# A change to a kernel

A Trainium2 kernel in raw Bass. Each change is traced through the code before it is run; then its result is given, and at the end why.

## The inputs

From the reference program:

~~~python
kernel_name = 'mk_decoder_preln_d2_seqx_r8_2e7b72'
~~~

The reference program's inputs, by name, type and shape:

~~~text
x: float32 [128, 64, 128]
ctx_1024: float32 [128, 64, 128]
mask_BxSxS2_ff0: float32 [128, 64, 64]
L0_attn_Wq: float32 [128, 1024]
L0_attn_Wkv: float32 [128, 128]
L0_attn_Wout: float32 [1024, 128]
L0_attn_bout: float32 [128]
L0_attn_rel_emb: float32 [32, 16]
L0_xattn_Wq: float32 [128, 128]
L0_xattn_bq: float32 [128]
L0_xattn_Wk: float32 [128, 128]
L0_xattn_bk: float32 [128]
L0_xattn_Wv: float32 [128, 128]
L0_xattn_bv: float32 [128]
L0_xattn_Wo: float32 [128, 128]
L0_xattn_bo: float32 [128]
L0_ffn_clip_x: float32 [1]
L0_ffn_clip_down: float32 [1]
L0_ffn_w_gate: float32 [352, 128]
L0_ffn_w_up: float32 [352, 128]
L0_ffn_w_down: float32 [128, 352]
L1_attn_norm1_w: float32 [128]
L1_attn_norm2_w: float32 [128]
L1_attn_g_wq: float32 [128, 128]
L1_attn_g_kv_down: float32 [128, 32]
L1_attn_g_k_up: float32 [32, 32]
L1_attn_g_v_up: float32 [32, 32]
L1_attn_g_wo: float32 [128, 128]
L1_attn_l_wq: float32 [128, 128]
L1_attn_l_wk: float32 [128, 32]
L1_attn_l_wv: float32 [128, 32]
L1_attn_l_wo: float32 [128, 128]
L1_xattn_Wq: float32 [128, 1024]
L1_xattn_bq: float32 [1024]
L1_xattn_Wk: float32 [128, 1024]
L1_xattn_bk: float32 [1024]
L1_xattn_Wv: float32 [128, 1024]
L1_xattn_bv: float32 [1024]
L1_xattn_Wo: float32 [1024, 128]
L1_xattn_bo: float32 [128]
L1_ffn_weight: float32 [128, 128]
L1_ffn_aux_weight1: float32 [128, 128]
L1_ffn_aux_weight2: float32 [128, 128]
L1_ffn_bias: float32 [128]
~~~

## The kernel

This version passes the check below. Parts that the changes do not touch are left out, as marked.

~~~python
from contextlib import ExitStack
import numpy as np
import concourse.bass as bass
from concourse import mybir
F32 = mybir.dt.float32
BF16 = mybir.dt.bfloat16
ALU = mybir.AluOpType
ACT = mybir.ActivationFunctionType
AX = mybir.AxisListType
P = 128
D = 128
S = 64
HEADS = 16
DH = 64
HD = 8
# ... lines 16 to 18 left out
FCH = [(0, 128), (128, 128), (256, 96)]
GROUP = 4
QMAX = 127.0
MAGIC = 12582912.0
# ... lines 23 to 26 left out
CONSTS = {}
def constants():
    cols, at = [], 0
# ... lines 30 to 57 left out
    return np.concatenate(cols, axis=1)
constants()
CW = sum(w for _, _, w in CONSTS.values())
def after(eng, sem, t, back=0, per=1):
    if isinstance(t, int) and t - back < 0:
        return
    eng.wait_ge(sem, (t - back + 1) * per)
def gate(k, eng):
    eng.sem_inc(k["gates"], 1)
# ... lines 67 to 70 left out
def skewed(eng, n, pieces, unroll=2):
    deepest = max(lag for lag, _ in pieces)
    start = min(-(-(deepest + 4) // unroll) * unroll, n)
    def step(u, parity):
        for lag, piece in pieces:
            t = u - lag
            if not isinstance(t, int) or 0 <= t < n:
                piece(t, (parity - lag) % unroll)
    for u in range(start):
        step(u, u % unroll)
    if start < n:
        with eng.Fori(start // unroll, n // unroll) as i:
            for m in range(unroll):
                step(i * unroll + m, m)
    for u in range(n, n + deepest):
        step(u, u % unroll)
def tile_of(tensor, t):
    return tensor[:, t * D:(t + 1) * D] if isinstance(t, int) else tensor[:, bass.ds(t * D, D)]
# ... lines 89 to 94 left out
    at, rows, width = CONSTS[name]
    return k["constant"][0:rows, at:at + width]
def allocator(nc, ctx, prefix):
    def sb(name, shape, dt=F32):
        return ctx.enter_context(nc.sbuf_tensor(f"{prefix}_{name}", shape, dt))
    def ps(name, dt=F32):
        return ctx.enter_context(nc.psum_tensor(f"{prefix}_{name}", [P, 2048 // (4 if dt == F32 else 2)], dt))
    def sem(name):
        handle = ctx.enter_context(nc.semaphore(f"{prefix}_{name}"))
        USED.add(handle.num)
        return handle
# ... lines 106 to 110 left out
        def _(pool):
            numbers = sorted(USED)
            first = 0
            for n in range(1, len(numbers) + 1):
                if n == len(numbers) or numbers[n] != numbers[n - 1] + 1:
                    pool.sem_clear(range(numbers[first], numbers[n - 1] + 1))
                    first = n
# ... lines 118 to 123 left out
    sb, _, _ = allocator(k["nc"], res, "late")
# ... lines 125 to 136 left out
    for to, frm in parts:
        sp.dma_start(to, frm, allow_slow_non_contiguous=True).then_inc(loaded, 16)
# ... lines 139 to 141 left out
    sb, _, _ = allocator(nc, res, "w")
    k["constant"] = sb("constant", [P, CW])
    k["X"] = sb("x", [P, k["NT"] * D])
    k["H"] = sb("h", [P, k["NT"] * D])
# ... lines 146 to 175 left out
        sb, ps, sem = allocator(nc, ctx, "prep")
# ... lines 177 to 197 left out
        loaded, cleared, tposed, tcopied = sem("loaded"), sem("cleared"), sem("transposed"), sem("transposes_copied")
# ... lines 199 to 252 left out
            def _(sp):
                sp.dma_start(*loads[0]).then_inc(first_loaded, 16)
                for to, frm in loads[2::2]:
                    sp.dma_start(to, frm, allow_slow_non_contiguous=True).then_inc(loaded, 16)
                for c0 in range(0, k["NT"], 8):
                    n = min(8, k["NT"] - c0)
                    sp.dma_start(k["X"][:, c0 * D:(c0 + n) * D].rearrange("p (t d) -> p t d", d=D),
                                 dr["x"].rearrange("(t p) d -> p t d", p=P)[:, c0:c0 + n, :]).then_inc(x_loaded, 16)
                sp.wait_ge(loaded, 16 * (len(loads) - 2))
                sp.wait_ge(x_loaded, 16 * -(-k["NT"] // 8))
            @block.scalar
            def _(act):
                act.dma_start(*loads[1]).then_inc(first_loaded, 16)
                for to, frm in loads[3::2]:
                    act.dma_start(to, frm, allow_slow_non_contiguous=True).then_inc(loaded, 16)
            @block.gpsimd
            def _(pool):
                pool.memset(k["ones"][:, :], 1.0).then_inc(cleared, 1)
                pool.memset(k["neg_half"][:, :], -0.5).then_inc(cleared, 1)
                pool.memset(k["eps_ln"][:, :], EPS_LN).then_inc(cleared, 1)
                pool.memset(k["eps_rms"][:, :], EPS_RMS).then_inc(cleared, 1)
                pool.memset(k["eps_qk"][:, :], HD * EPS_RMS).then_inc(cleared, 1)
                pool.memset(fmax[:, :], 1.0).then_inc(cleared, 1)
                pool.memset(k["f_sg"][:, :], 0.0).then_inc(cleared, 1)
                pool.memset(k["f_su"][:, :], 0.0).then_inc(cleared, 1)
# ... lines 278 to 379 left out
    sb, ps, sem = allocator(nc, ctx, prefix + "n")
# ... lines 381 to 395 left out
    pool.tensor_tensor(norm["rstd"][:, s:s + 1], norm["ve"][:, s:s + 1], k["neg_half"][:, 0:1], ALU.pow).then_inc(norm["rstd_done"], 1)
# ... lines 397 to 401 left out
def wide_attention(k, cross):
    nc, NT, X = k["nc"], k["NT"], k["X"]
# ... lines 404 to 407 left out
    scale = float(DH) ** -0.5
    with ExitStack() as ctx:
        sb, ps, sem = allocator(nc, ctx, name)
# ... lines 411 to 433 left out
        q_psum, q_done, k_done, v_psum, v_done = sem("q_psum"), sem("q"), sem("k"), sem("v_psum"), sem("v")
# ... lines 435 to 437 left out
        y_psum, xb_done, x_done = sem("y_psum"), sem("x_plus_bias"), sem("x")
        with nc.Block() as block:
            if cross:
                @block.sync
                def _(sp):
                    def load(t, s):
                        after(sp, cT_psum, t, 2)
                        src = k["dram"]["ctx_1024"]
                        src = src[t * P:(t + 1) * P, :] if isinstance(t, int) else src[bass.ds(t * P, P), :]
                        sp.dma_start(cx[:, s, :], src).then_inc(ctx_in[s], 16)
                    skewed(sp, NT, [(0, load)])
            @block.tensor
            def _(pe):
# ... lines 451 to 509 left out
                def attend(t, s):
# ... lines 511 to 514 left out
                    for b in range(2):
                        after(pe, o_done, t, 1, per=2)
                        pe.wait_ge(p_done, t * 2 + b + 1)
                        if cross:
                            for n in range(8):
                                for e in range(2):
                                    last = pe.matmul(oo[b][e * 64:e * 64 + 64, n * S:(n + 1) * S], vz[:, s, b, n, e, :],
                                                     pt[:, s, b, n * S:(n + 1) * S], start=True, stop=True)
                        else:
                            last = pe.matmul(oo[b][:, :], vz[:, s, b, 0, :, :].rearrange("p a b -> p (a b)"),
                                             pt[:, s, b, :], start=True, stop=True)
                        last.then_inc(o_psum, 1)
                def output(t, s):
                    after(pe, o_done, t, per=2)
                    after(pe, x_done, t, 1)
                    for n in range(8):
                        last = pe.matmul(yy[:, 0:D], oT[:, s, n, :, :].rearrange("p a b -> p (a b)"), wo[:, n, :],
# ... lines 532 to 541 left out
            def _(act):
# ... lines 543 to 554 left out
                def keys(t, s):
                    after(act, s_psum, t, 2, per=2)
                    for b in range(2):
                        act.wait_ge(k_psum, t * 2 + b + 1)
                        for c in range(4):
                            ch = 4 * b + c
                            act.activation(kT[:, s, ch, :], pp[b][:, c * P:(c + 1) * P], ACT.Identity,
                                           bias=k["x_bk"][:, ch:ch + 1]).then_inc(k_done, 1)
# ... lines 563 to 578 left out
                def turned(t, s):
# ... lines 580 to 586 left out
                def exponent(t, s):
                    after(act, shifted, t, per=2)
                    act.activation(sc[:, s, :, :, :], sc[:, s, :, :, :], ACT.Exp,
                                   scale=scale if cross else 1.0).then_inc(exp_done, 1)
# ... lines 591 to 604 left out
            def _(dve):
                def measure(t, s):
                    norm_measure(k, norm, dve, tile_of(X, t), t, s)
                def apply(t, s):
                    norm_apply(norm, dve, tile_of(X, t), t, s)
                def queries(t, s):
                    after(dve, s_psum, t, 2, per=2)
                    for b in range(2):
                        dve.wait_ge(q_psum, t * 2 + b + 1)
                        for half in range(2):
                            r = slice(half * 64, half * 64 + 64)
                            for seq in range(2):
                                last = dve.tensor_tensor(qz[r, s, 4 * b:4 * b + 4, seq, half * 64:half * 64 + 64],
# ... lines 618 to 658 left out
            def _(pool):
                def rsqrt(t, s):
                    norm_rsqrt(k, norm, pool, t, s)
                def normalise(t, s):
                    after(pool, inv_done, t)
                    v = sc[:, s, :, :, :].rearrange("p b c j -> p (b c) j")
                    pool.tensor_tensor(v, v, bcast(rs[:, s, :], 2, S), ALU.mult).then_inc(prob_done, 1)
                skewed(pool, NT, [(0, rsqrt), (3, normalise)])
def narrow_cross_attention(k):
    nc, NT, X = k["nc"], k["NT"], k["X"]
    ident = const(k, "ident")
    heads = const(k, "head_of_row")
    scale = float(HD) ** -0.5
    VW = HD + 1
    with ExitStack() as ctx:
        sb, ps, sem = allocator(nc, ctx, "ca")
# ... lines 675 to 695 left out
        zeroed, one = sem("zeroed"), sem("ones")
        cT_psum, cT_done, q_psum, q_done, k_done, kz_done = (sem("cT_psum"), sem("cT"), sem("qk_psum"), sem("q"),
# ... lines 698 to 702 left out
        oT_psum, oT_done, y_psum, xb_done, x_done = (sem("outT_psum"), sem("outT"), sem("y_psum"),
                                                     sem("x_plus_bias"), sem("x"))
        with nc.Block() as block:
            @block.sync
            def _(sp):
                def load(t, s):
                    at = slice(t * P, (t + 1) * P) if isinstance(t, int) else bass.ds(t * P, P)
                    after(sp, cT_psum, t, 2)
                    sp.dma_start(cx[:, s, :], k["dram"]["ctx_1024"][at, :]).then_inc(ctx_in[s], 16)
                    after(sp, biased, t, 2, per=2)
                    sp.dma_start(mask[:, s, :], k["dram"]["mask"][at, :]).then_inc(mask_in[s], 16)
                skewed(sp, NT, [(0, load)])
            @block.tensor
            def _(pe):
                def turn(t, s):
# ... lines 718 to 721 left out
                    pe.transpose(misc[:, 0:P], norm["xn"][:, s, :], ident).then_inc(norm["xT_psum"], 1)
                    pe.transpose(misc[:, P:2 * P], cx[:, s, :], ident).then_inc(cT_psum, 1)
                def project(t, s):
                    after(pe, norm["xT_done"], t)
                    after(pe, cT_done, t)
                    after(pe, q_done, t, 1, per=4)
                    after(pe, k_done, t, 1, per=4)
                    for g in range(2):
                        pe.matmul(misc2[:, g * P:(g + 1) * P], k["c_wq"][:, g, :, :].rearrange("p a b -> p (a b)"), norm["xT"][:, s, :],
                                  start=True, stop=True)
                    for g in range(2):
                        last = pe.matmul(misc2[:, (2 + g) * P:(3 + g) * P], k["c_wk"][:, g, :, :].rearrange("p a b -> p (a b)"),
                                         cT[:, s, :], start=True, stop=True)
                    last.then_inc(q_psum, 1)
                def project_values(t, s):
                    pe.wait_ge(cT_done, min(t + 2, NT) if isinstance(t, int) else t + 2)
                    after(pe, v_done, t, 1, per=4)
                    pe.matmul(misc[:, 2 * P:3 * P], cT[:, s, :], k["c_wv"][:, :], start=True, stop=True).then_inc(v_psum, 1)
                def scores(t, s):
                    after(pe, q_done, t, per=4)
# ... lines 742 to 746 left out
                def turn_probs(t, s):
                    after(pe, exp_done, t)
                    for b in range(2):
                        after(pe, p_done, t, 1, per=2)
                        for n in range(4):
                            h = 8 * b + 2 * n
                            last = pe.transpose(pp[b][:, n * P:(n + 1) * P],
                                                sc[:, s, h:h + 2, :].rearrange("p a b -> p (a b)"), ident)
                        last.then_inc(p_psum, 1)
                def attend(t, s):
# ... lines 757 to 759 left out
                    for n in range(8):
                        for b in range(2):
                            r = slice(b * 64, b * 64 + 64)
                            last = pe.matmul(av[r, n * 2 * VW:(n + 1) * 2 * VW], pt[:, s, n, r],
                                             vz[:, s, n, b, :, :].rearrange("p e d -> p (e d)"), start=True, stop=True)
                    last.then_inc(a_psum, 1)
                def turn_out(t, s):
                    after(pe, o_done, t)
                    after(pe, x_done, t, 1)
                    pe.transpose(yy[:, 0:P], o[:, s, :, :].rearrange("p h d -> p (h d)"), ident).then_inc(oT_psum, 1)
                def output(t, s):
                    after(pe, oT_done, t)
                    pe.matmul(yy[:, P:2 * P], oT[:, s, :], k["c_wo"][:, :], start=True, stop=True).then_inc(y_psum, 1)
                pe.wait_ge(zeroed, 3)
                pe.wait_ge(one, 2)
                skewed(pe, NT, [(6, turn_out), (5, turn_probs), (6, output), (2, project), (3, project_values), (5, attend),
                                (3, scores), (1, turn)])
            @block.scalar
            def _(act):
                def turned(t, s):
                    after(act, cT_psum, t)
                    after(act, v_psum, t, 2)
                    act.activation(norm["xT"][:, s, :], misc[:, 0:P], ACT.Copy).then_inc(norm["xT_done"], 1)
                    act.activation(cT[:, s, :], misc[:, P:2 * P], ACT.Copy).then_inc(cT_done, 1)
                def values(t, s):
                    after(act, v_psum, t)
                    after(act, a_psum, t, 2)
                    for b in range(2):
                        for e in range(2):
                            act.activation(vz[e * 64:e * 64 + 64, s, :, b, e, 0:HD],
                                           misc[b * 64:b * 64 + 64, 2 * P:3 * P].rearrange("p (n e d) -> p n e d", n=8, e=2)[:, :, e, :],
                                           ACT.Copy).then_inc(v_done, 1)
# ... lines 792 to 794 left out
                def probsT(t, s):
                    after(act, a_psum, t, 2)
                    for b in range(2):
                        act.wait_ge(p_psum, t * 2 + b + 1)
                        act.activation(pt[:, s, 4 * b:4 * b + 4, :].rearrange("p a b -> p (a b)"), pp[b][:, :], ACT.Copy).then_inc(p_done, 1)
                def outT(t, s):
                    after(act, oT_psum, t)
                    act.activation(oT[:, s, :], yy[:, 0:P], ACT.Copy).then_inc(oT_done, 1)
                def queries_keys(t, s):
# ... lines 804 to 807 left out
                    for b in range(2):
                        r = slice(b * 64, b * 64 + 64)
                        for g in range(2):
                            act.activation(kt[r, s, g, :], v[r, 1, g, b, :], ACT.Identity, bias=k["c_bk"][r, g:g + 1]).then_inc(k_done, 1)
                    for b in range(2):
                        r = slice(b * 64, b * 64 + 64)
                        for g in range(2):
                            act.activation(qz[r, s, g, b * S:b * S + S], v[r, 0, g, b, :], ACT.Identity, bias=k["c_bq"][r, g:g + 1]).then_inc(q_done, 1)
                act.wait_ge(zeroed, 3)
                act.wait_ge(one, 2)
                skewed(act, NT, [(6, outT), (5, probsT), (2, queries_keys), (3, values), (4, exponent), (1, turned)])
            @block.vector
            def _(dve):
                def measure(t, s):
                    norm_measure(k, norm, dve, tile_of(X, t), t, s)
                def apply(t, s):
                    norm_apply(norm, dve, tile_of(X, t), t, s)
                def softmax(t, s):
                    landed(dve, mask_in, t, s)
                    after(dve, p_psum, t, 2, per=2)
                    for g in range(2):
                        dve.wait_ge(s_psum, t * 2 + g + 1)
                        dve.scalar_tensor_tensor(out=sc[:, s, 8 * g:8 * g + 8, :], in0=ss[g][:, :].rearrange("p (h j) -> p h j", j=S),
                                                 scalar=scale, in1=bcast(mask[:, s, :], 1, 8),
                                                 op0=ALU.mult, op1=ALU.add).then_inc(biased, 1)
                    after(dve, biased, t, per=2)
                    dve.tensor_reduce(mx[:, s, :], sc[:, s, :, :], AX.X, ALU.max).then_inc(max_done, 1)
                    after(dve, max_done, t)
                    dve.tensor_tensor(sc[:, s, :, :], sc[:, s, :, :], bcast(mx[:, s, :], 2, S), ALU.subtract).then_inc(shifted, 1)
                def normalise(t, s):
# ... lines 838 to 842 left out
                    dve.tensor_tensor(o[:, s, :, :], v[:, :, 0:HD], bcast(rs[:, s, :], 2, HD), ALU.mult).then_inc(o_done, 1)
                def residual(t, s):
                    after(dve, y_psum, t)
                    after(dve, xb_done, t)
                    dve.tensor_tensor(tile_of(X, t), yy[:, P:2 * P], xb[:, s, :], ALU.add).then_inc(x_done, 1)
                def copy_x(t, s):
                    dve.tensor_tensor(xb[:, s, :], tile_of(X, t), k["c_row"][:, :], ALU.add).then_inc(xb_done, 1)
                dve.memset(qz[:, :, :, :], 0.0).then_inc(zeroed, 1)
                dve.memset(vz[:, :, :, :, :, :], 0.0).then_inc(zeroed, 1)
                dve.memset(kz[:, :, :, :, :], 0.0).then_inc(zeroed, 1)
                dve.wait_ge(zeroed, 3)
                for e in range(2):
                    v = vz[e * 64:e * 64 + 64, :, :, :, e, HD].rearrange("p s n b -> p (s n) b")
                    dve.memset(v, 1.0).then_inc(one, 1)
                skewed(dve, NT, [(4, softmax), (6, residual), (0, measure), (1, apply), (5, copy_x), (5, normalise)])
            @block.gpsimd
            def _(pool):
                def rsqrt(t, s):
                    norm_rsqrt(k, norm, pool, t, s)
                def blocks(t, s):
                    after(pool, k_done, t, per=4)
                    after(pool, s_psum, t, 2, per=2)
                    for g in range(2):
                        pool.tensor_tensor(kz[:, s, g, :, :], bcast(kt[:, s, g, :], 1, 8), bcast(heads, 2, S), ALU.mult).then_inc(kz_done, 1)
                pool.wait_ge(zeroed, 3)
                skewed(pool, NT, [(0, rsqrt), (2, blocks)])
def ffn(k):
    nc, NT, X, H = k["nc"], k["NT"], k["X"], k["H"]
    ident = const(k, "ident")
    NG = NT // GROUP
    GW = GROUP * P
    with ExitStack() as ctx:
# ... lines 875 to 881 stand in the diff
        sact = sb("sact", [P, 2])
        sinv = sb("sinv", [P, 2])
        sgate = sb("sgate", [P, 3])
        sup = sb("sup", [P, 3])
        sdown = sb("sdown", [P, D])
        scales = [sem(f"scales{n}") for n in range(2)]
        stats_done, mv_done, ve_done, rstd_done, normed = sem("stats"), sem("mean_var"), sem("var_eps"), sem("rstd"), sem("normed")
        stats, mv = sb("stats", [P, 2, GROUP, 6]), sb("mv", [P, 2, GROUP, 2])
        ve, rstd = sb("ve", [P, 2, GROUP]), sb("rstd", [P, 2, GROUP])
        def scale_steps(dve, n, top_ready):
            dve.wait_ge(top_ready, 1)
            dve.tensor_scalar(sig[:, n:n + 1], sig[:, n:n + 1], 1.0, None, ALU.add).then_inc(scales[n], 1)
            dve.wait_ge(scales[n], 1)
            dve.reciprocal(sig[:, n:n + 1], sig[:, n:n + 1]).then_inc(scales[n], 1)
            dve.wait_ge(scales[n], 2)
            dve.scalar_tensor_tensor(out=sact[:, n:n + 1], in0=sig[:, n:n + 1], scalar=1.0 / QMAX, in1=alltop[:, n:n + 1],
# ... lines 898 to 909 stand in the diff
                    for n in range(GROUP):
                        dve.bn_stats(stats[:, s, n, :], tile_of(X, g * GROUP + n)).then_inc(stats_done, 1)
                def mean_variance(g, s):
                    after(dve, stats_done, g, per=GROUP)
                    after(dve, normed, g, 2, per=GROUP)
# ... lines 915 to 930 stand in the diff
                dve.tensor_scalar(sgate[:, :], k["f_sg"][:, :], sact[:, 0:1], None, ALU.mult)
                dve.tensor_scalar(sup[:, :], k["f_su"][:, :], sact[:, 0:1], None, ALU.mult)
            @block.gpsimd
            def _(pool):
                def rsqrt(g, s):
                    after(pool, mv_done, g, per=GROUP)
                    pool.tensor_tensor(ve[:, s, :], mv[:, s, :, 1], bcast(k["eps_ln"][:, 0], 1, GROUP), ALU.add).then_inc(ve_done, 1)
# ... lines 938 to 945 stand in the diff
            xr = sb2("xr", [P, 2, GW])
            xq = sb2("xq", [P, 2, GW], BF16)
            xqT = sb2("xqT", [P, 2, GW], BF16)
            sil = sb2("sil", [P, 3, GW])
# ... lines 950 to 956 stand in the diff
                return tensor[:, g * GW:(g + 1) * GW] if isinstance(g, int) else tensor[:, bass.ds(g * GW, GW)]
# ... lines 958 to 968 stand in the diff
                        dve.tensor_scalar(xq[:, s, :], xr[:, s, :], MAGIC, None, ALU.subtract).then_inc(q_done, 1)
                    def hidden(c):
                        f0, fn = FCH[c]
                        def piece(g, s):
                            dve.wait_ge(u_psum, g * 3 + c + 1)
                            dve.wait_ge(s_done, g * 3 + c + 1)
                            cols = slice(g * GW, (g + 1) * GW) if isinstance(g, int) else bass.ds(g * GW, GW)
# ... lines 976 to 994 stand in the diff
                    def turn(g, s):
                        after(pe, q_done, g)
                        after(pe, t_done, g, 2)
                        for n in range(GROUP):
                            last = pe.transpose(tp[s][:, n * P:(n + 1) * P], xq[:, s, n * P:(n + 1) * P], identb[:, :])
                        last.then_inc(t_psum, 1)
                    def products(g, s):
                        after(pe, t_done, g)
                        for c, (f0, fn) in enumerate(FCH):
                            after(pe, s_done, g, 1, per=3)
# ... lines 1005 to 1013 stand in the diff
                        act.activation(xqT[:, s, :], tp[s][:, 0:GW], ACT.Copy).then_inc(t_done, 1)
                    def silu(g, s):
                        for c, (f0, fn) in enumerate(FCH):
# ... lines 1017 to 1042 stand in the diff
                                          yp[s][:, :].rearrange("p (n c) -> p n c", n=GROUP), bcast(sdown[:, :], 1, GROUP),
                                          ALU.mult).then_inc(scaled, 1)
# ... lines 1045 to 1070 stand in the diff
    groups = const(k, "group_of_row")
    mask = const(k, "mask_local" if local else "mask_global")
    rope = const(k, "rope_local" if local else "rope_global")
    w, wo = k["s_w"][local], k["s_wo"][local]
    VW = HD + 1
    NQK = HEADS + KVG
    with ExitStack() as ctx:
        sb, ps, sem = allocator(nc, ctx, "lo" if local else "gl")
        stats, mv = sb("stats", [P, 2, 6]), sb("mv", [P, 2, 2])
        ve, rstd = sb("ve", [P, 2]), sb("rstd", [P, 2])
        rstats, rmv = sb("rstats", [P, 2, 6]), sb("rmv", [P, 2, 2])
        ms, rms = sb("ms", [P, 2]), sb("rms", [P, 2])
        hn = sb("hn", [P, 2, D])
        hT = sb("hT", [P, 2, P])
        rc, rsn = sb("rc", [P, 2, NQK, HD]), sb("rsn", [P, 2, NQK, HD])
        rot, sq = sb("rot", [P, 2, NQK, HD]), sb("sq", [P, 2, NQK, HD])
        qk_ms, qk_r = sb("qk_ms", [P, 2, NQK]), sb("qk_r", [P, 2, NQK])
        qn = sb("qn", [P, 2, 4, 4, HD])
        kn = sb("kn", [P, 2, KVG, HD])
        qT = sb("qT", [P, 2, 2, 4, S])
        kz = sb("kz", [P, 2, 2, KVG, S])
        vz = sb("vz", [P, 4, 2, 2, 2, VW])
        pr = sb("pr", [P, 2, 8, 2, S])
        rs = sb("rs", [P, 2, HEADS])
        o = sb("o", [P, 2, HEADS, HD])
# ... lines 1096 to 1099 left out
        names = ("stats", "mean_var", "var_eps", "rstd", "hidden", "rms_stats", "rms_mean_var", "mean_square", "rms_ve",
                 "rms", "normed", "hT_psum", "hT", "qkv_psum", "cos", "sin", "rotated", "squared", "qk_ms", "qk_mse", "qk_r",
                 "qkn", "v", "qkT_psum", "qT", "k_blocks", "scores_psum", "exp", "av_psum", "inverse", "out",
                 "outT_psum", "outT", "y_psum", "hsum", "x", "zeroed", "masked", "ones")
        sg = {n: sem(n) for n in names}
        late_loaded = sem("late_weights")
        with nc.Block() as block:
            if not local:
                @block.sync
                def _(sp):
                    load_late_weights(k, sp, late_loaded)
            @block.tensor
            def _(pe):
                def turn(t, four):
                    s = four % 2
                    after(pe, sg["normed"], t)
# ... lines 1116 to 1132 left out
                def scores(t, four):
# ... lines 1134 to 1136 left out
                    for b in range(2):
                        after(pe, sg["exp"], t, 1, per=2)
                        for g in range(2):
                            last = pe.matmul(ss[b][:, g * 256:(g + 1) * 256],
                                             kz[:, s, b, 2 * g:2 * g + 2, :].rearrange("p g j -> p (g j)"),
                                             qT[:, s, b, :, :].rearrange("p r i -> p (r i)"), start=True, stop=True)
                        last.then_inc(sg["scores_psum"], 1)
                def attend(t, four):
# ... lines 1145 to 1148 left out
                    for n in range(8):
                        for b in range(2):
                            last = pe.matmul(av[b * 64:b * 64 + 64, n * 2 * VW:(n + 1) * 2 * VW], pr[:, s, n, b, :],
                                             vz[:, four, n // 4, b, :, :].rearrange("p e d -> p (e d)"), start=True, stop=True)
                    last.then_inc(sg["av_psum"], 1)
# ... lines 1154 to 1158 left out
                def output(t, four):
                    s = four % 2
                    after(pe, sg["outT"], t)
                    pe.matmul(yy[:, P:2 * P], oT[:, s, :], wo[:, :], start=True, stop=True).then_inc(sg["y_psum"], 1)
                pe.wait_ge(sg["masked"], 8)
                pe.wait_ge(sg["ones"], 2)
                skewed(pe, NT, [(4, turn_queries_keys), (6, turn_out), (2, project), (5, attend), (6, output), (1, turn), (4, scores)], 4)
            @block.scalar
            def _(act):
                def turned(t, four):
# ... lines 1169 to 1171 left out
                    act.activation(hT[:, s, :], misc[:, 0:P], ACT.Copy).then_inc(sg["hT"], 1)
                def values(t, four):
# ... lines 1174 to 1176 left out
                    for b in range(2):
                        for e in range(2):
                            act.activation(vz[e * 64:e * 64 + 64, four, :, b, e, 0:HD],
                                           qkv[b * 64:b * 64 + 64, D + 32:D + 64].rearrange("p (n e d) -> p n e d", n=2, e=2)[:, :, e, :],
                                           ACT.Copy).then_inc(sg["v"], 1)
                def queriesT(t, four):
# ... lines 1183 to 1185 left out
                    act.activation(qT[0:32, s, :, :, :].rearrange("p b r i -> p r b i"),
                                   tq[0:32, :].rearrange("p (r b i) -> p r b i", r=4, b=2), ACT.Copy).then_inc(sg["qT"], 1)
                def key_blocks(t, four):
# ... lines 1189 to 1191 left out
                    for g in range(KVG):
                        act.activation(kz[0:32, s, :, g, :], tk[0:32, 0:P].rearrange("p (b j) -> p b j", b=2), ACT.Copy,
                                       scale=groups[0:32, g:g + 1]).then_inc(sg["k_blocks"], 1)
                def exponent(t, four):
                    s = four % 2
                    after(act, sg["av_psum"], t, 2)
                    for b in range(2):
                        act.wait_ge(sg["scores_psum"], t * 2 + b + 1)
                        act.activation(pr[:, s, :, b, :], ss[b][:, :].rearrange("p (n i) -> p n i", i=S), ACT.Exp,
                                       scale=HD * float(HD) ** -0.5).then_inc(sg["exp"], 1)
                def outT(t, four):
                    s = four % 2
                    after(act, sg["outT_psum"], t)
                    act.activation(oT[:, s, :], yy[:, 0:P], ACT.Copy).then_inc(sg["outT"], 1)
                act.wait_ge(sg["ones"], 2)
                skewed(act, NT, [(4, queriesT), (6, outT), (4, key_blocks), (2, values), (1, turned), (4, exponent)], 4)
            @block.vector
            def _(dve):
                def hidden(t, four):
                    s = four % 2
                    dve.bn_stats(stats[:, s, :], tile_of(X, t)).then_inc(sg["stats"], 1)
                def hidden_mean(t, four):
                    s = four % 2
                    after(dve, sg["stats"], t)
                    after(dve, sg["rstd"], t, 2)
                    gate(k, dve)
                    dve.bn_aggr(mv[:, s, :], stats[:, s, :]).then_inc(sg["mean_var"], 1)
                def hidden_epsilon(t, four):
                    s = four % 2
                    after(dve, sg["mean_var"], t)
                    dve.tensor_scalar(ve[:, s:s + 1], mv[:, s, 1:2], EPS_LN, None, ALU.add).then_inc(sg["var_eps"], 1)
                def normed_hidden(t, four):
                    s = four % 2
                    after(dve, sg["rstd"], t)
                    dve.tensor_scalar(tile_of(H, t), tile_of(X, t), mv[:, s, 0:1], rstd[:, s:s + 1],
                                      ALU.subtract, ALU.mult).then_inc(sg["hidden"], 1)
                def rms_measure(t, four):
                    s = four % 2
                    if not local:
                        after(dve, sg["hidden"], t)
                        gate(k, dve)
                    dve.bn_stats(rstats[:, s, :], tile_of(H, t)).then_inc(sg["rms_stats"], 1)
                def rms_mean(t, four):
                    s = four % 2
                    after(dve, sg["rms_stats"], t)
                    gate(k, dve)
                    dve.bn_aggr(rmv[:, s, :], rstats[:, s, :]).then_inc(sg["rms_mean_var"], 1)
                def rms_square(t, four):
# ... lines 1240 to 1242 left out
                    dve.scalar_tensor_tensor(out=ms[:, s:s + 1], in0=rmv[:, s, 0:1], scalar=rmv[:, s, 0:1], in1=rmv[:, s, 1:2],
                                             op0=ALU.mult, op1=ALU.add).then_inc(sg["mean_square"], 1)
                def rms_epsilon(t, four):
                    s = four % 2
                    after(dve, sg["mean_square"], t)
                    dve.tensor_scalar(ms[:, s:s + 1], ms[:, s:s + 1], EPS_RMS, None, ALU.add).then_inc(sg["rms_ve"], 1)
                def rms_apply(t, four):
# ... lines 1250 to 1252 left out
                    dve.tensor_scalar(hn[:, s, :], tile_of(H, t), rms[:, s:s + 1], None, ALU.mult).then_inc(sg["normed"], 1)
                def rotate(t, four):
# ... lines 1255 to 1258 left out
                    dve.tensor_tensor(rc[:, s, :, :], qk, bcast(rope[:, 0:HD], 1, NQK), ALU.mult).then_inc(sg["cos"], 1)
                    sn = rsn[:, s, :, :].rearrange("p h (i two) -> p h i two", two=2)
                    sin = rope[:, HD:2 * HD].rearrange("p (i two) -> p i two", two=2)
                    for n in range(2):
                        dve.tensor_tensor(sn[:, :, :, n], pairs[:, :, :, 1 - n], bcast(sin[:, :, n], 1, NQK), ALU.mult).then_inc(sg["sin"], 1)
                def rotate_sum(t, four):
# ... lines 1265 to 1267 left out
                    dve.tensor_tensor(rot[:, s, :, :], rc[:, s, :, :], rsn[:, s, :, :], ALU.add).then_inc(sg["rotated"], 1)
                def qk_measure(t, four):
                    s = four % 2
                    after(dve, sg["rotated"], t)
                    dve.tensor_tensor(sq[:, s, :, :], rot[:, s, :, :], rot[:, s, :, :], ALU.mult).then_inc(sg["squared"], 1)
                def qk_sum(t, four):
# ... lines 1274 to 1276 left out
                    dve.tensor_reduce(qk_ms[:, s, :], sq[:, s, :, :], AX.X, ALU.add).then_inc(sg["qk_ms"], 1)
# ... lines 1278 to 1307 left out
                def residual_x(t, four):
# ... lines 1309 to 1332 left out
            def _(pool):
                def rsqrt(t, four):
                    s = four % 2
                    after(pool, sg["var_eps"], t)
                    after(pool, sg["hidden"], t, 2)
                    pool.tensor_tensor(rstd[:, s:s + 1], ve[:, s:s + 1], k["neg_half"][:, 0:1], ALU.pow).then_inc(sg["rstd"], 1)
                def rms_rsqrt(t, four):
                    s = four % 2
                    after(pool, sg["rms_ve"], t)
                    after(pool, sg["normed"], t, 2)
                    pool.tensor_tensor(rms[:, s:s + 1], ms[:, s:s + 1], k["neg_half"][:, 0:1], ALU.pow).then_inc(sg["rms"], 1)
                def qk_rsqrt(t, four):
                    s = four % 2
                    after(pool, sg["qk_mse"], t)
                    after(pool, sg["qkn"], t, 2, per=2)
                    pool.tensor_tensor(qk_r[:, s, :], qk_ms[:, s, :], k["neg_half"][:, 0:NQK], ALU.pow).then_inc(sg["qk_r"], 1)
                shift = 0 if local else 2
                front = [] if local else [(0, rsqrt)]
                skewed(pool, NT, front + [(shift, rms_rsqrt), (2 + shift, qk_rsqrt)], 4)
def last_layer(k):
    nc, NT, X = k["nc"], k["NT"], k["X"]
    NG, GW = NT // GROUP, GROUP * P
    ident = const(k, "ident")
    with ExitStack() as ctx:
        sb, ps, sem = allocator(nc, ctx, "la")
        stats, mv = sb("stats", [P, 2, GROUP, 6]), sb("mv", [P, 2, GROUP, 2])
        ve, rstd = sb("ve", [P, 2, GROUP]), sb("rstd", [P, 2, GROUP])
        xn = sb("xn", [P, 2, GROUP, D])
        xT = sb("xT", [P, 2, GW])
# ... lines 1362 to 1366 left out
        stats_done, mv_done, ve_done, rstd_done, normed = sem("stats"), sem("mean_var"), sem("var_eps"), sem("rstd"), sem("normed")
        xT_psum, xT_done, y_psum, tanh_done, back_psum = sem("xT_psum"), sem("xT"), sem("y_psum"), sem("tanh"), sem("back_psum")
        out_done, stored = sem("out"), [sem(f"stored{s}") for s in range(2)]
        with nc.Block() as block:
            @block.tensor
            def _(pe):
                def turn(g, s):
                    after(pe, normed, g, per=GROUP)
                    after(pe, xT_done, g, 2)
                    for n in range(GROUP):
                        last = pe.transpose(turned_ps[s][:, n * P:(n + 1) * P], xn[:, s, n, :], ident)
                    last.then_inc(xT_psum, 1)
                def product(g, s):
                    after(pe, xT_done, g)
                    after(pe, tanh_done, g, 2)
                    pe.matmul(product_ps[s][:, :], k["l_w"][:, :], xT[:, s, :], start=True, stop=True).then_inc(y_psum, 1)
                def turn_back(g, s):
                    after(pe, tanh_done, g)
                    after(pe, out_done, g, 2)
                    for n in range(GROUP):
                        last = pe.transpose(back_ps[s][:, n * P:(n + 1) * P], th[:, s, n * P:(n + 1) * P], ident)
                    last.then_inc(back_psum, 1)
                skewed(pe, NG, [(1, turn), (2, product), (3, turn_back)])
            @block.scalar
            def _(act):
                def turned(g, s):
                    after(act, xT_psum, g)
                    after(act, y_psum, g, 2)
                    act.activation(xT[:, s, :], turned_ps[s][:, :], ACT.Copy).then_inc(xT_done, 1)
                def tanh(g, s):
                    after(act, y_psum, g)
                    after(act, back_psum, g, 2)
                    act.activation(th[:, s, :], product_ps[s][:, :], ACT.Tanh, bias=k["l_bias"][:, 0:1]).then_inc(tanh_done, 1)
                skewed(act, NG, [(1, turned), (2, tanh)])
            @block.vector
            def _(dve):
                def statistics(g, s):
                    for n in range(GROUP):
                        dve.bn_stats(stats[:, s, n, :], tile_of(X, g * GROUP + n)).then_inc(stats_done, 1)
                def mean_variance(g, s):
# ... lines 1407 to 1411 left out
                def apply(g, s):
                    after(dve, rstd_done, g)
                    after(dve, xT_psum, g, 2)
                    for n in range(GROUP):
                        dve.tensor_scalar(xn[:, s, n, :], tile_of(X, g * GROUP + n), mv[:, s, n, 0:1], rstd[:, s, n:n + 1],
                                          ALU.subtract, ALU.mult).then_inc(normed, 1)
# ... lines 1418 to 1424 left out
            def _(pool):
                def rsqrt(g, s):
                    after(pool, mv_done, g, per=GROUP)
                    pool.tensor_tensor(ve[:, s, :], mv[:, s, :, 1], bcast(k["eps_ln"][:, 0], 1, GROUP), ALU.add).then_inc(ve_done, 1)
                    after(pool, ve_done, g)
                    after(pool, normed, g, 2, per=GROUP)
                    pool.tensor_tensor(rstd[:, s, :], ve[:, s, :], k["neg_half"][:, 0:GROUP], ALU.pow).then_inc(rstd_done, 1)
                skewed(pool, NG, [(0, rsqrt)])
            @block.sync
            def _(sp):
                def store(g, s):
                    after(sp, out_done, g)
                    at = slice(g * GW, (g + 1) * GW) if isinstance(g, int) else bass.ds(g * GW, GW)
                    sp.dma_start(k["dram"]["out"][at, :].rearrange("(n p) d -> p n d", p=P),
                                 out[:, s, :].rearrange("p (n d) -> p n d", n=GROUP)).then_inc(stored[s], 16)
                skewed(sp, NG, [(0, store)])
                for s in range(2):
                    sp.wait_ge(stored[s], 16 * len(range(s, NG, 2)))
# ... lines 1443 to 1473 left out
~~~

## The check

Each version is built for the chip and then run in the instruction-level simulator with its race detector on. The run must end, and the outputs must be finite and agree with the reference within bounds. A version can fail by a data race, a semaphore race, a deadlock, NaN or inf, wrong values, a read of memory that it has not written, or a refusal by the build. The simulator fills memory that was never written with NaN and refuses most reads of bytes that still belong to an earlier tile. The race detector takes semaphore waits and drains, with what follows from them, as order. Queue order serves between TensorE's matmuls and transposes, except in the row-tile case below; on another engine it does not order a compute instruction's write after an earlier compute instruction's read, whatever the distance. It also counts as data races, when nothing orders them, two engines on one PSUM bank and 32-partition quadrant, reads included; two matmuls from different row tiles of one tiling mode into one bank and quadrant; and two Pool instructions in which different Q7 cores both read or both write the same 16 partitions, the cores being counted from each operand's start partition. A wait on an engine's compute instruction covers its earlier compute instructions. Most reads of SBUF or PSUM bytes last written under another tensor's name are refused, padding included.

## Change 1, to the kernel above

~~~diff
--- before.py
+++ after.py
@@ -875,7 +875,9 @@
         sb, ps, sem = allocator(nc, ctx, "ff")
         HT = sb("hidden", [P, 3, NT * P])
         identb = sb("identb", [P, P], BF16)
-        amax = sb("amax", [P, 3])
+        amax = sb("amax", [P, NG, 3])
+        xmax = sb("xmax", [P, NG])
+        offset = sb("offset", [P, 2, GROUP])
         top = sb("top", [P, 2])
         alltop = sb("alltop", [P, 2])
         sig = sb("sig", [P, 2])
@@ -898,12 +900,18 @@
                                      op0=ALU.mult, op1=ALU.mult).then_inc(scales[n], 1)
             dve.wait_ge(scales[n], 3)
             dve.reciprocal(sinv[:, n:n + 1], sact[:, n:n + 1]).then_inc(scales[n], 1)
-        e_done, top_done, all_done, cleared = sem("exp_clip"), sem("top"), sem("all_top"), sem("cleared")
+        e_done, top_done, all_done, offset_done = sem("exp_clip"), sem("top"), sem("all_top"), sem("offset")
         with nc.Block() as block:
             @block.scalar
             def _(act):
                 act.activation(sig[:, :], k["f_clip"][:, :], ACT.Exp, scale=-1.0).then_inc(e_done, 1)
                 act.activation(identb[:, :], ident, ACT.Copy)
+                def apply(g, s):
+                    after(act, offset_done, g)
+                    for n in range(GROUP):
+                        act.activation(tile_of(H, g * GROUP + n), tile_of(X, g * GROUP + n), ACT.Identity,
+                                       bias=offset[:, s, n:n + 1], scale=rstd[:, s, n:n + 1]).then_inc(normed, 1)
+                skewed(act, NG, [(1, apply)])
             @block.vector
             def _(dve):
                 def statistics(g, s):
@@ -915,16 +923,19 @@
                     gate(k, dve)
                     for n in range(GROUP):
                         dve.bn_aggr(mv[:, s, n, :], stats[:, s, n, :]).then_inc(mv_done, 1)
-                def apply(g, s):
+                def offsets(g, s):
                     after(dve, rstd_done, g)
-                    for n in range(GROUP):
-                        t = g * GROUP + n
-                        dve.tensor_scalar(tile_of(H, t), tile_of(X, t), mv[:, s, n, 0:1], rstd[:, s, n:n + 1],
-                                          ALU.subtract, ALU.mult).then_inc(normed, 1)
-                dve.memset(amax[:, :], 0.0).then_inc(cleared, 1)
-                skewed(dve, NG, [(2, apply), (0, statistics), (0, mean_variance)])
-                dve.wait_ge(normed, NT)
-                dve.tensor_reduce(top[:, 0:1], H[:, :], AX.X, ALU.max, apply_absolute_value=True).then_inc(top_done, 1)
+                    after(dve, normed, g, 2, per=GROUP)
+                    dve.scalar_tensor_tensor(out=offset[:, s, :], in0=mv[:, s, :, 0], scalar=-1.0, in1=rstd[:, s, :],
+                                             op0=ALU.mult, op1=ALU.mult).then_inc(offset_done, 1)
+                def largest(g, s):
+                    after(dve, normed, g, per=GROUP)
+                    cols = slice(g * GW, (g + 1) * GW) if isinstance(g, int) else bass.ds(g * GW, GW)
+                    to = xmax[:, g:g + 1] if isinstance(g, int) else xmax[:, bass.ds(g, 1)]
+                    dve.tensor_reduce(to, H[:, cols], AX.X, ALU.max, apply_absolute_value=True).then_inc(top_done, 1)
+                skewed(dve, NG, [(1, offsets), (0, statistics), (3, largest), (0, mean_variance)])
+                dve.wait_ge(top_done, NG)
+                dve.tensor_reduce(top[:, 0:1], xmax[:, :], AX.X, ALU.max).then_inc(top_done, 1)
                 dve.wait_ge(e_done, 1)
                 scale_steps(dve, 0, all_done)
                 dve.wait_ge(scales[0], 4)
@@ -938,8 +949,9 @@
                     after(pool, ve_done, g)
                     after(pool, normed, g, 2, per=GROUP)
                     pool.tensor_tensor(rstd[:, s, :], ve[:, s, :], k["neg_half"][:, 0:GROUP], ALU.pow).then_inc(rstd_done, 1)
+                pool.memset(HT[96:P, 2, :], 0.0)
                 skewed(pool, NG, [(0, rsqrt)])
-                pool.wait_ge(top_done, 1)
+                pool.wait_ge(top_done, NG + 1)
                 pool.partition_all_reduce(alltop[:, 0:1], top[:, 0:1], P, bass.bass_isa.ReduceOp.max).then_inc(all_done, 1)
         with ExitStack() as c2:
             sb2, ps2, sem2 = allocator(nc, c2, "up")
@@ -950,7 +962,7 @@
             tp = [ps2(f"tp{n}", BF16) for n in range(2)]
             gp = [ps2(f"g{n}") for n in range(3)]
             up = [ps2(f"u{n}") for n in range(3)]
-            r1, r2, q_done, t_psum, t_done = sem2("clip_high"), sem2("rounded"), sem2("quantised"), sem2("xT_psum"), sem2("xT")
+            r1, r2, q_done, t_psum, t_done = sem2("rounded"), sem2("clipped"), sem2("quantised"), sem2("xT_psum"), sem2("xT")
             g_psum, u_psum, s_done, h_done = sem2("gate_psum"), sem2("up_psum"), sem2("silu"), sem2("hidden")
             top2, all2 = sem2("top"), sem2("all_top")
             def group_of(tensor, g):
@@ -958,11 +970,6 @@
             with nc.Block() as block:
                 @block.vector
                 def _(dve):
-                    def clip_high(g, s):
-                        dve.tensor_scalar(xr[:, s, :], group_of(H, g), sinv[:, 0:1], QMAX, ALU.mult, ALU.min).then_inc(r1, 1)
-                    def clip_low(g, s):
-                        after(dve, r1, g)
-                        dve.tensor_scalar(xr[:, s, :], xr[:, s, :], -QMAX - 1.0, MAGIC, ALU.max, ALU.add).then_inc(r2, 1)
                     def integers(g, s):
                         after(dve, r2, g)
                         after(dve, t_psum, g, 2)
@@ -976,19 +983,25 @@
                             dve.scalar_tensor_tensor(out=HT[0:fn, c, cols], in0=up[c][0:fn, :], scalar=sup[0:fn, c:c + 1],
                                                      in1=sil[0:fn, c, :], op0=ALU.mult, op1=ALU.mult).then_inc(h_done, 1)
                         return piece
-                    skewed(dve, NG, [(3, hidden(0)), (0, clip_high), (3, hidden(1)), (0, clip_low), (3, hidden(2)), (0, integers)])
-                    dve.wait_ge(h_done, 3 * NG)
-                    for c, (f0, fn) in enumerate(FCH):
-                        last = dve.tensor_reduce(amax[0:fn, c:c + 1], HT[0:fn, c, :], AX.X, ALU.max, apply_absolute_value=True)
-                    last.then_inc(top2, 1)
-                    dve.wait_ge(top2, 1)
-                    dve.tensor_reduce(top[:, 1:2], amax[:, :], AX.X, ALU.max).then_inc(top2, 1)
+                    def largest(g, s):
+                        cols = slice(g * GW, (g + 1) * GW) if isinstance(g, int) else bass.ds(g * GW, GW)
+                        to = amax[:, g, :] if isinstance(g, int) else amax[:, bass.ds(g, 1), :].rearrange("p g c -> p (g c)")
+                        after(dve, h_done, g, per=3)
+                        dve.tensor_reduce(to, HT[:, :, cols], AX.X, ALU.max, apply_absolute_value=True).then_inc(top2, 1)
+                    skewed(dve, NG, [(4, hidden(0)), (1, integers), (4, hidden(1)), (4, hidden(2)), (5, largest)])
+                    dve.wait_ge(top2, NG)
+                    dve.tensor_reduce(top[:, 1:2], amax[:, :, :].rearrange("p g c -> p (g c)"), AX.X, ALU.max).then_inc(top2, 1)
                     scale_steps(dve, 1, all2)
                     dve.wait_ge(scales[1], 4)
                     dve.tensor_scalar(sdown[:, :], k["f_sd"][:, :], sact[:, 1:2], None, ALU.mult)
                 @block.gpsimd
                 def _(pool):
-                    pool.wait_ge(top2, 2)
+                    def clipped(g, s):
+                        after(pool, r1, g)
+                        gate(k, pool)
+                        pool.tensor_scalar(xr[:, s, :], xr[:, s, :], MAGIC + QMAX, MAGIC - QMAX - 1.0, ALU.min, ALU.max).then_inc(r2, 1)
+                    skewed(pool, NG, [(0, clipped)])
+                    pool.wait_ge(top2, NG + 1)
                     pool.partition_all_reduce(alltop[:, 1:2], top[:, 1:2], P, bass.bass_isa.ReduceOp.max).then_inc(all2, 1)
                 @block.tensor
                 def _(pe):
@@ -1005,9 +1018,12 @@
                             pe.matmul(gp[c][0:fn, :], k["f_wg"][:, f0:f0 + fn], xqT[:, s, :], start=True, stop=True).then_inc(g_psum, 1)
                             after(pe, h_done, g, 1, per=3)
                             pe.matmul(up[c][0:fn, :], k["f_wu"][:, f0:f0 + fn], xqT[:, s, :], start=True, stop=True).then_inc(u_psum, 1)
-                    skewed(pe, NG, [(1, turn), (2, products)])
+                    skewed(pe, NG, [(2, turn), (3, products)])
                 @block.scalar
                 def _(act):
+                    def scaled(g, s):
+                        after(act, q_done, g, 2)
+                        act.activation(xr[:, s, :], group_of(H, g), ACT.Copy, bias=MAGIC, scale=sinv[:, 0:1]).then_inc(r1, 1)
                     def turned(g, s):
                         after(act, t_psum, g)
                         after(act, u_psum, g, 2, per=3)
@@ -1017,26 +1033,21 @@
                             act.wait_ge(g_psum, g * 3 + c + 1)
                             after(act, h_done, g, 1, per=3)
                             act.activation(sil[0:fn, c, :], gp[c][0:fn, :], ACT.Silu, scale=sgate[0:fn, c:c + 1]).then_inc(s_done, 1)
-                    skewed(act, NG, [(1, turned), (2, silu)])
+                    skewed(act, NG, [(2, turned), (0, scaled), (3, silu)])
         with ExitStack() as c3:
             sb3, ps3, sem3 = allocator(nc, c3, "dn")
             hr = sb3("hr", [P, 2, 3, GW])
             hq = sb3("hq", [P, 2, 3, GW], BF16)
             yt = sb3("yt", [P, 2, GW])
             yp = [ps3(f"y{n}") for n in range(2)]
-            r1, r2, q_done, y_psum, scaled, x_done = sem3("clip_high"), sem3("rounded"), sem3("quantised"), sem3("y_psum"), sem3("scaled"), sem3("x")
+            r1, r2, q_done, y_psum, scaled, x_done = sem3("rounded"), sem3("clipped"), sem3("quantised"), sem3("y_psum"), sem3("scaled"), sem3("x")
             with nc.Block() as block:
                 @block.vector
                 def _(dve):
-                    def clip_high(g, s):
-                        cols = slice(g * GW, (g + 1) * GW) if isinstance(g, int) else bass.ds(g * GW, GW)
-                        after(dve, q_done, g, 2, per=3)
-                        for c, (f0, fn) in enumerate(FCH):
-                            dve.tensor_scalar(hr[0:fn, s, c, :], HT[0:fn, c, cols], sinv[0:fn, 1:2], QMAX, ALU.mult, ALU.min).then_inc(r1, 1)
-                    def clip_low(g, s):
-                        after(dve, r1, g, per=3)
-                        for c, (f0, fn) in enumerate(FCH):
-                            dve.tensor_scalar(hr[0:fn, s, c, :], hr[0:fn, s, c, :], -QMAX - 1.0, MAGIC, ALU.max, ALU.add).then_inc(r2, 1)
+                    def integers(g, s):
+                        after(dve, r2, g)
+                        after(dve, y_psum, g, 2)
+                        dve.tensor_scalar(hq[:, s, :, :], hr[:, s, :, :], MAGIC, None, ALU.subtract).then_inc(q_done, 1)
                     def scale_down(g, s):
                         after(dve, y_psum, g)
                         dve.tensor_tensor(yt[:, s, :].rearrange("p (n c) -> p n c", n=GROUP),
@@ -1045,26 +1056,33 @@
                     def residual_x(g, s):
                         after(dve, scaled, g)
                         dve.tensor_tensor(group_of(X, g), group_of(X, g), yt[:, s, :], ALU.add).then_inc(x_done, 1)
-                    skewed(dve, NG, [(0, clip_high), (3, scale_down), (0, clip_low), (3, residual_x)])
+                    skewed(dve, NG, [(2, integers), (4, scale_down), (4, residual_x)])
                 @block.scalar
                 def _(act):
-                    def integers(g, s):
-                        after(act, r2, g, per=3)
-                        after(act, y_psum, g, 2)
-                        for c, (f0, fn) in enumerate(FCH):
-                            act.activation(hq[0:fn, s, c, :], hr[0:fn, s, c, :], ACT.Copy, bias=-MAGIC).then_inc(q_done, 1)
-                    skewed(act, NG, [(1, integers)])
+                    def scaled(g, s):
+                        cols = slice(g * GW, (g + 1) * GW) if isinstance(g, int) else bass.ds(g * GW, GW)
+                        after(act, q_done, g, 2)
+                        act.activation(hr[:, s, :, :], HT[:, :, cols], ACT.Copy, bias=MAGIC, scale=sinv[:, 1:2]).then_inc(r1, 1)
+                    skewed(act, NG, [(0, scaled)])
+                @block.gpsimd
+                def _(pool):
+                    def clipped(g, s):
+                        after(pool, r1, g)
+                        gate(k, pool)
+                        v = hr[:, s, :, :].rearrange("p c i -> p (c i)")
+                        pool.tensor_scalar(v, v, MAGIC + QMAX, MAGIC - QMAX - 1.0, ALU.min, ALU.max).then_inc(r2, 1)
+                    skewed(pool, NG, [(1, clipped)])
                 @block.tensor
                 def _(pe):
                     def down(g, s):
-                        after(pe, q_done, g, per=3)
+                        after(pe, q_done, g)
                         after(pe, scaled, g, 2)
                         for n in range(GROUP):
                             for c, (f0, fn) in enumerate(FCH):
                                 last = pe.matmul(yp[s][:, n * P:(n + 1) * P], hq[0:fn, s, c, n * P:(n + 1) * P],
                                                  k["f_wd"][0:fn, c, :], start=(c == 0), stop=(c == 2))
                         last.then_inc(y_psum, 1)
-                    skewed(pe, NG, [(2, down)])
+                    skewed(pe, NG, [(3, down)])
 def narrow_self_attention(k, local):
     nc, NT, X, H = k["nc"], k["NT"], k["X"], k["H"]
     ident = const(k, "ident")
~~~

### Trace

1. Hunks in order.
- Allocation: `amax` becomes [P, NG, 3]; new `xmax` [P, NG], `offset` [P, 2, GROUP].
- Semaphore `cleared` replaced by `offset_done`.
- Block 1 ACT: new `apply` writes H from X, `offset`, `rstd`; increments `normed`.
- Block 1 DVE: `offsets`, `largest` (into `xmax`), final reduce; `amax` memset removed; `top_done` reaches NG+1.
- Block 1 Pool: `memset(HT[96:P, 2, :])`; waits `top_done` ≥ NG+1.
- Block 2: `r1`/`r2` renamed; the DVE clips and their `r1` wait are removed; DVE `largest` into `amax`; Pool `clipped` in place on `xr`; ACT `scaled` writes `xr` by Copy with `scale=sinv[:, 0:1]`; new lags.
- Block 3: DVE `integers`, ACT `scaled`, Pool `clipped`, each over all 128 partitions of `hr`/`hq`; `q_done` now one per group; new lags.

2. Block 1, instruction order per step u.
DVE runs `offsets(u-1)`, `statistics(u)`, `largest(u-3)`, `mean_variance(u)`. ACT runs `apply(u-1)` and Pool runs `rsqrt(u)`.
Can the waits cycle?
- `offsets(0)` needs `rstd_done` ≥ 1, which comes from `rsqrt(0)`, which needs `mv_done` ≥ 4 from DVE step 0.
- `apply(0)` needs `offset_done` ≥ 1, issued in DVE step 1.
- `mean_variance(2)` needs `normed` ≥ 4, from `apply(0)`.
- `largest(0)` in step 3 needs `normed` ≥ 4.
- Middle trip g=5: `rsqrt(5)` waits `normed` ≥ 16, given by `apply(3)`, whose offset was issued in step 4.
- Last trip: `largest(NG-1)` needs 4·NG; ACT gives 4 per group.
Every producer lies earlier, so no cycle forms.

3. Block 1 slot reuse, s = g % 2.
- `offset[s]` is rewritten at g after `normed` ≥ 4(g-1), so `apply(g-2)` has finished reading it.
- `mv[s]` is rewritten by `mean_variance(g)` after the same wait. `apply(g-2)` follows `offset_done(g-2)`, which follows `rstd_done(g-2)`, so both the DVE read and the Pool read of `mv` are covered.
- `rstd[s]` is rewritten after `normed(g-2)`, which covers both its readers. ACT's read of `rstd` is ordered through `offset_done`.
- `stats[s]` is rewritten by `statistics(g)` and was read by `mean_variance(g-2)`. `offsets(g-1)` precedes it on the queue with `rstd_done` ≥ g, which follows `mv_done` ≥ 4g; for g=2 that is 8, covering `mean_variance(0)` and (1).
- `ve[s]` is rewritten after `mv_done(g)`, which follows `normed(g-2)` and so the pow of g-2.
- `xmax` columns are distinct and are read after `top_done` ≥ NG. Pool waits NG+1, the count of the final reduce; only DVE increments it.
All closed by printed waits.

4. Values of the norm. `x*rstd + (-mean*rstd)` equals the old expression up to rounding. Identity with a pointer bias already stands in the kernel (`bias=k["c_bk"]`). The Trainium skill, "ScalarE: Activation LUTs", states that scale and bias may each be an immediate or a per-partition pointer, which covers both pointers here.

5. Who writes `HT[96:128, 2, :]` before `largest` and block 3 read it? The Pool memset does, under the name `HT`, starting at partition 96. It has no increment of its own, but the Pool instructions after it increment `rstd_done` and `all_done`, and a wait on those covers it. DVE waits on `all_done` in `scale_steps`. The rsqrt instructions next to it touch other tensors. `amax` is now written on all 128 partitions by `largest`, so the removed memset is not missed.

6. Operand legality of `scaled`: Copy with an immediate bias and a pointer scale. `key_blocks` has Copy with `scale=groups[...]`, and the old block 3 had Copy with `bias=-MAGIC`. The statement cited in step 4 lets the two forms combine. In block 3 the input `HT[:, :, cols]` is [128, 3, 512] with a stride inside the row, and the output `hr[:, s]` has the same shape. Pool `tensor_scalar` works on SBUF only, with input and output both from partition 0, so each core keeps its own 16 partitions.

7. Arithmetic. MAGIC = 1.5·2^23, where the fp32 spacing is 1, so `x*sinv + MAGIC` rounds to an integer. MAGIC+127 = 12583039 and MAGIC−128 = 12582784 are exact. Clipping after rounding gives the same result as clipping before, since the bounds are integers. Is the rounding the same as before? The same skill text states a fused multiply-add with a single rounding, so only near-ties can differ by one step. Values −128..127 are exact in bf16. Zeroed HT rows give MAGIC, then 0.

8. Block 2 order.
DVE step u: `hidden0(u-4)`, `integers(u-1)`, `hidden1`, `hidden2`, `largest(u-5)`. ACT: `turned(u-2)`, `scaled(u)`, `silu(u-3)`. PE: `turn(u-2)`, `products(u-3)`.
- `scaled(0)` → `clipped(0)` → `integers(0)` (`q_done` 1) → `turn(0)` → `turned(0)`.
- `scaled(2)` in ACT step 2 waits `q_done` ≥ 1, already met.
- `turned(2)` in ACT step 4 waits `u_psum` ≥ 3. `products(0)` has no back waits and needs only `t_done` ≥ 1.
- `products(1)` waits `s_done` ≥ 3 (`silu(0)`, ACT step 3) and `h_done` ≥ 3 (`hidden(0)`, DVE step 4). The `integers(3)` interleaved there needs `scaled(3)` (ACT step 3) and `turn(1)`.
- Does `turned(g)` in step g+2 block what it needs? It needs `products(g-2)`, hence `hidden(g-3)` in DVE step g+1 with `integers(g)`. That needs `scaled(g)` from ACT step g and `silu(g-3)` from ACT step g, both earlier. `turn(g-2)` sits in PE step g, ahead of `products(g-2)`.
The chain is free of cycles down to g = NG−1.

9. Block 2 hazards.
- `xr[s]`: `scaled(g)` waits `q_done` ≥ g−1, covering `integers(g-2)` and, through `r2`, `clipped(g-2)`. The old unguarded rewrite of `xr` is gone.
- `xq[s]` is guarded by `t_psum(g-2)`.
- `largest(g)` waits `h_done` ≥ 3(g+1), and later `hidden` writes go to other columns.
- `top2` reaches NG, then NG+1, matching Pool's wait.
- PSUM `gp`/`up`: ACT reads only `gp` and `tp`, DVE only `up`; the back waits are unchanged.
- ACT reads `sinv[:, 0:1]` and H, written in block 1. ACT's read of `sgate`, written last in block 1 with no increment, already crosses that same block end, so the boundary must order engines for `silu`.

10. Block 3. `scaled(g)` waits `q_done` ≥ g−1. `clipped(g)` waits `r1` ≥ g+1. `integers(g)` waits `r2` ≥ g+1 and `y_psum` ≥ g−1. `down(g)` waits `q_done` ≥ g+1 and the semaphore `scaled` ≥ g−1.
Does `def scaled` inside the ACT function shadow the semaphore? It is local to that function; the DVE and PE closures see the name from `ffn`. In block 2 the function is likewise local.
`scale_down(g-2)` is in DVE step g+2, after `integers(g)`, which needs `clipped(g)` and, of PE, only `down(g-2)`. That needs `scale_down(g-4)` from step g, so there is no cycle.

11. `yt[s]` reuse. `scale_down(g)` writes `yt[s]`, and `residual_x(g-2)` read it on the same engine. `x_done` is never waited on, and the only wait in `scale_down` is `y_psum` ≥ g+1. What does that wait cover?
- `down(g)` follows `q_done` ≥ g+1, that is `integers(g)` in DVE step g+2.
- Step g+2 runs `integers(g)`, `scale_down(g-2)`, `residual_x(g-2)`, so `integers(g)` precedes the read.
- `down(g)` also follows `scale_down(g-2)`, again before the read.
- DVE's own waits in between: `residual_x(g-1)` waits for `scale_down(g-1)` (`scaled` ≥ g). That instruction is in step g+3, later on the queue than `residual_x(g-2)`, and a wait on a compute instruction covers the engine's earlier compute instructions.
For g=2, `residual_x(1)` waits `scaled` ≥ 2, which covers `residual_x(0)`, and it precedes `scale_down(2)` in step 6. The write is ordered after the read.

12. Weighing. No wait count mismatches, no cycle, and every slot reuse is closed. The riskiest accesses are the full-partition reads of `HT[:, :, cols]`, closed by `pool.memset(HT[96:P, 2, :], 0.0)`, and the `yt` rewrite, closed by `after(dve, scaled, g)`. The remaining risks are a build refusal of a new operand form and rounding differences at ties. The forecast is a pass.

Verdict before the run: it passes the check (chance of passing: 73 in 100).

### Result

The version failed with a data race.

~~~text
RaceCondition: Serialization hazard (Pool instruction with Q7 core 0 writing SBUF partitions 96-111 then Pool instruction with Q7 core 6 writing SBUF partitions 96-111): the earlier instruction is Pool instruction #462 and engine Pool is only synchronized with Pool instructions through #461 when the current instruction issues; two Q7 cores both reading, or both writing, the same 16 SBUF partitions at the same time can corrupt data and hang the Pool engine (seen on trn2 hardware). Make the Pool engine wait for the earlier instruction's completion before it issues the current one.
Earlier instruction:
I-4325 :  PL Memset out=[dt.float32@ff_hidden_set+2375680:[[24576, 32], [1, 8192]]] mode=Const constant=0 
Current instruction:
I-4327 :  PL TensorTensor wait:S[ff_mean_var]>=4 out=[dt.float32@ff_ve_set:[[8, 128], [1, 4]]] in=[dt.float32@ff_mv_set+1:[[16, 128], [2, 4]], dt.float32@w_eps_ln_set:[[1, 128], [0, 4]]] op=AluOpType.add  update:S[ff_var_eps]++1
~~~

## Trying a fix

The message names Pool #462, the memset of `ff_hidden`, and a later Pool add into `ff_ve`. The change's line `pool.memset(HT[96:P, 2, :], 0.0)` writes 32 partitions from 96, and Q7 cores are counted from the operand's start, so core 0 writes 96-111. The add writes all 128 partitions of `ve`, where core 6 owns 96-111. Its only wait, `ff_mean_var` >= 4, comes from DVE and does not follow the memset, so Pool is known complete only through #461. Different tensors do not help: the hazard is by partition. The repair must give each core its own partitions or make Pool wait. Starting the memset at partition 0 does the former without a semaphore; rows 0-95 are overwritten later by `hidden(2)`. The other printed Pool operands of the change start at partition 0.

~~~diff
--- before.py
+++ after.py
@@ -950,5 +950,5 @@
                     after(pool, normed, g, 2, per=GROUP)
                     pool.tensor_tensor(rstd[:, s, :], ve[:, s, :], k["neg_half"][:, 0:GROUP], ALU.pow).then_inc(rstd_done, 1)
-                pool.memset(HT[96:P, 2, :], 0.0)
+                pool.memset(HT[:, 2, :], 0.0)
                 skewed(pool, NG, [(0, rsqrt)])
                 pool.wait_ge(top_done, NG + 1)
~~~

With 128 partitions from 0, core 6 writes 96-111 in both instructions, so the named pair disappears. The new risk is that the memset also covers rows 0-95, which `hidden(2)` writes in the next block. DVE first waits on `all_done` in `scale_steps`, which follows the memset on Pool, so that rewrite is ordered. No count or allocation changes. A fault hidden behind this early stop, in operand forms or rounding, is the main remaining risk. Chance of passing: 83 in 100.

The patched version passed the check.

The run confirms that starting the memset at partition 0 cures the fault; the patched version was not run on a chip. No order is added and the change is kept whole, though rows 0-95 of chunk 2 are now zeroed before `hidden(2)` overwrites them. The cause's "The repair must give each core its own partitions or make Pool wait" is too narrow: another engine could clear the rows.

## Why change 1 failed

The rule that decides the case is the check's: two Pool instructions in which different Q7 cores both read or both write the same 16 partitions race, whatever the tensors, unless a wait or an explicit drain orders Pool after the earlier one. Before the change no Pool memset preceded the `ve` line in this block.

The Trainium skill, "GPSIMD Engine Reference", states that consecutive Pool instructions are no barrier between cores. On trn2 such a meeting has been seen to corrupt data and hang the engine; whether the cores meet depends on timing.

The trace in hindsight. Step 5 reached the pair and closed it with "The rsqrt instructions next to it touch other tensors." It had just noted "starting at partition 96" and "no increment of its own", but took disjoint tensors to make Pool neighbours safe. Counting cores for `HT[96:P, 2, :]` against `ve[:, s, :]` would have shown the race. Step 6 applied this test to `tensor_scalar` but not to the memset, and step 12 then listed the memset as a closing line.

Step 9 is false in "The old unguarded rewrite of `xr` is gone". The old `clip_low(g-1)` waited on `r1` for `clip_high(g-1)`, which follows `integers(g-2)` on the queue, so the rewrite by `clip_high(g)` was ordered. The wait counts in steps 2, 3, 8 and 11 hold on recount.

To carry over. When a change adds or moves a Pool compute instruction, count cores from each operand's start partition for it and for the other Pool instructions that no wait orders against it, near or far. Where different cores both write or both read the same 16 partitions, even in different tensors, look for a wait by Pool that follows the earlier instruction's completion, or an explicit drain between them.
